# A change to a kernel

A Trainium2 kernel in raw Bass. Each change is traced through the code before it is run; then its result is given, and at the end why.

## The inputs

From the reference program:

~~~python
kernel_name = 'mk_seq_postln_d1_jaxref_r8_6d6125'
~~~

The reference program's inputs, by name, type and shape:

~~~text
L0_attn_x: float32 [16, 512, 128]
L0_attn_w_qkv: float32 [384, 128]
L0_attn_w_proj: float32 [128, 128]
L0_attn_q_norm_w: float32 [8]
L0_attn_k_norm_w: float32 [8]
L0_ffn_w_q: float32 [2048, 128]
L0_ffn_keys: float32 [8, 32, 2, 128]
L0_ffn_expert_down: float32 [1024, 128]
L0_ffn_expert_up: float32 [1024, 128]
L0_ffn_norm_w: float32 [128]
~~~

## The kernel

This version passes the check below. Parts that the changes do not touch are left out, as marked.

~~~python
import concourse.bass as bass
from concourse import mybir
from contextlib import ExitStack
from itertools import islice
class Signal:
    def __init__(self, sem, per_batch, seed=0):
        self.sem, self.per_batch, self.seed = sem, per_batch, seed
    def value(self, b, n):
        assert self.seed + n >= 1 or (isinstance(b, int) and b * self.per_batch + self.seed + n >= 1)
        return b * self.per_batch + (self.seed + n)
def attention_then_peer_layer(nc, x, w_qkv, w_proj, q_norm_w, k_norm_w, w_q, keys, expert_down, expert_up,
                              norm_w, rope_table, out):
# ... lines 13 to 16 left out
    BATCH, T, D = x.shape
    NT = T // P
    NH, HD = 16, 8
    NPAIR = NH // 2
    SLOTS = 8
# ... lines 22 to 31 left out
    UNITS = 5 * 2
    NG = NH // 4
    ctx = ExitStack()
    with ctx:
# ... lines 36 to 57 left out
        xT = sb("xT", [P, T], fp32)
# ... lines 59 to 61 left out
        AT_QK, AT_NORM1, AT_NORM2 = slice(0, NQK), slice(NQK, NQK + 2 * NT), slice(NQK + 2 * NT, NQK + 3 * NT)
# ... lines 63 to 101 left out
        CHUNK = 32
        ROW_OF = [CHUNK * c for c in (0, 1, 2, 3, 4, 5, 2, 3)]
        onehot = sb("onehot", [P, 6 * CHUNK, P], bf16)
# ... lines 105 to 110 left out
        tmp = onehot[:, :, :].rearrange("p t c -> p (t c)").bitcast(fp32)
# ... lines 112 to 137 left out
        def signal(name, per_batch, seed=0):
            return Signal(sem(name), per_batch, seed)
# ... lines 140 to 158 left out
        qk_turned = signal("qk_turned", 2 * NG)
        qT_done = signal("qT_done", NG)
        kT_done = signal("kT_done", NG)
        s_ready = signal("s_ready", NG * UNITS)
        exp_done = signal("exp_done", NG * UNITS)
        pv_done = signal("pv_done", NG, 1)
        oT_done = signal("oT_done", NG, 1)
        rden_done = signal("rden_done", NG)
        o_done = signal("o_done", NG)
# ... lines 168 to 171 left out
        shift2_done = signal("shift2_done", 1)
        xn_ready = signal("xn_ready", 1)
        xn_done = signal("xn_done", 1)
        sims_ready = signal("sims_ready", NT)
        sel_ready = signal("sel_ready", 1)
        hid_ready = signal("hid_ready", NHI)
        sims_done = signal("sims_done", NT)
        topv_done = signal("topv_done", NT)
        top1_done = signal("top1_done", NT, 2)
        i12_done = signal("i12_done", NT)
        cand_done = signal("cand_done", NT, 1)
        fsel_done = signal("fsel_done", NT)
        top2_done = signal("top2_done", NT)
        hotc_done = signal("hotc_done", NT)
        gat_done = signal("gat_done", NT)
        numbers_turned = signal("numbers_turned", NT)
        hid_done = signal("hid_done", NHI, 2)
# ... lines 189 to 194 stand in the diff
        ln2 = signal("ln2", 4, 3 * 4)
        root_steps = signal("root_steps", ROOT_STEPS)
        kept = signal("kept", 1, 1)
        out_ready = signal("out_ready", 1)
        seeded = [out_stored, hid_done, kept, pv_done, oT_done, ln1, dec, ln2, cand_done, top1_done, g_free]
        peak_ready = signal("peak_ready", NT * NH)
        peak_done = signal("peak_done", NT * NH)
        shift_steps = signal("shift_steps", 1 + 4 * NT)
        shift_turned = signal("shift_turned", NT)
        shift_added = signal("shift_added", NT)
        bound_steps = sem("bound_steps")
# ... lines 206 to 218 stand in the diff
        def number(uses, use):
            return [name for name, _ in uses].index(use)
        def wait_read(eng, b, uses, i):
            for s, n in uses[i][1]:
                eng.wait_ge(s.sem, s.value(b, n - s.per_batch if i < 0 else n))
        def a_filled(b, use):
            return a_ready.value(b, number(A_USES, use) + 1)
        def wait_a_empty(eng, b, use):
            wait_read(eng, b, A_USES, number(A_USES, use) - 1)
        def bank_s(use, n):
            return S[S_ORDER.index((use, n)) % 2]
        def wait_s_empty(eng, b, nxt, use, n):
            i = S_ORDER.index((use, n)) - 2
            while i >= 0:
                before, k = S_ORDER[i]
                of = b if before in ("scores", "v") else nxt
                if of is not None:
                    eng.wait_ge(S_READ[before].sem, S_READ[before].value(of, k + 1))
                    return
                i -= 2
            if b is not None:
                last = (qT_done, kT_done)[i + 2]
                eng.wait_ge(last.sem, last.value(b, NG))
        def bank_hid(c):
            return F[c % 2]
        F_XN, F_SEL = F[0], F[1]
        def bank_sims(t):
            return F[(t + 1) % 2]
# ... lines 247 to 255 stand in the diff
        def _(sp):
            loads = [
                (wq_raw, w_q.rearrange("(g p) d -> p g d", p=P)),
                (keys_raw, keys.rearrange("(c h) k s d -> (h k) c s d", c=2)),
                (wqkv_raw, w_qkv.rearrange("(g p) d -> p g d", p=P)),
                (wproj_raw, w_proj),
                (down_raw, expert_down.rearrange("(g p) d -> p g d", p=P)),
                (up[:, :, :], expert_up.rearrange("(g p) d -> p g d", p=P)),
                (normw[:, :], norm_w.rearrange("(p a) -> p a", a=1)),
                (qkw[:, 0, :], q_norm_w.rearrange("(a n) -> a n", a=1).to_broadcast([P, HD])),
                (qkw[:, 1, :], k_norm_w.rearrange("(a n) -> a n", a=1).to_broadcast([P, HD])),
                (rope[:, :, :, :], rope_table.rearrange("(t p) c d -> p t c d", p=P)),
            ]
            for dst, src in loads:
                sp.dma_start(dst, src).then_inc(w_loaded, 16)
            def load_xa(b):
                sp.dma_start(xa[:, :, :], x[b].rearrange("(t p) d -> p t d", p=P)).then_inc(xa_loaded.sem, 16)
# ... lines 273 to 301 left out
        def _(pool):
# ... lines 303 to 313 left out
            for i in range(2):
                rows, own, other = slice(64 * i, 64 * i + 64), slice(NHI * i, NHI * i + NHI), slice(NHI - NHI * i, 2 * NHI - NHI * i)
# ... lines 316 to 320 left out
            def rotate(b, half):
                pool.wait_ge(ms_done.sem, ms_done.value(b, half + 1))
                for i in range(2):
                    for dst, tab in ((qk_a, cosw), (qk_u, sinw)):
                        w = tab[:, 2 * half + i].unsqueeze(2).to_broadcast([P, 2, NH, HD])
                        pool.tensor_tensor(dst[:, half, :, i], qk_r[:, half, :, i], w, ALU.mult)\
                            .then_inc(rope_done.sem, 1)
                pool.wait_ge(rope_done.sem, rope_done.value(b, 4 * half + 4))
                a, u, r = (x[:, half].rearrange("p s t h d -> p (s t h) d") for x in (qk_a, qk_u, qk_r))
                pool.tensor_tensor(r[:, :, 0:4], a[:, :, 0:4], u[:, :, 4:8], ALU.subtract).then_inc(rot_done.sem, 1)
                pool.tensor_tensor(r[:, :, 4:8], a[:, :, 4:8], u[:, :, 0:4], ALU.add).then_inc(rot_done.sem, 1)
# ... lines 332 to 343 left out
            def candidates(b, t):
# ... lines 345 to 354 left out
                for dst, one, two in ((candv, topv[:, t, 0], topv[:, t, 1]), (cande, i12[:, 0], i12[:, 1])):
                    c = dst[:, t % 2]
                    pool.tensor_tensor(c[:, :, 0:8], one[:, :, 0:1].to_broadcast([P, H, 8]), two, ALU.add)
                    pool.tensor_tensor(c[:, :, 8:12], one[:, :, 1:2].to_broadcast([P, H, 4]), two[:, :, 0:4],
                                       ALU.add)
                    pool.tensor_tensor(c[:, :, 12:16].rearrange("p h (a b) -> p h a b", a=2),
                                       one[:, :, 2:4].unsqueeze(3).to_broadcast([P, H, 2, 2]),
                                       two[:, :, 0:2].unsqueeze(2).to_broadcast([P, H, 2, 2]), ALU.add)
                    last = pool.tensor_tensor(c[:, :, 16:20], one[:, :, 4:8],
                                              two[:, :, 0:1].to_broadcast([P, H, 4]), ALU.add)
                last.then_inc(cand_done.sem, 1)
            def gather(b, t):
                pool.wait_ge(hotc_done.sem, hotc_done.value(b, t + 1))
                g = gat[:, t % 2]
                pool.tensor_tensor(g, g, cande[:, t % 2].rearrange("p h c -> p c h").unsqueeze(3)
                                   .to_broadcast([P, NCAND, H, TOPK]), ALU.mult)\
                    .then_inc(gat_done.sem, 1)
            def keep_rows(b):
                pool.wait_ge(ln1.sem, ln1.value(b, ln1.per_batch))
                pool.wait_ge(ln2.sem, ln2.value(b, 1 - ln2.per_batch))
# ... lines 375 to 385 stand in the diff
                    candidates(late, 0)
                if nxt is not None:
                    third_parts(nxt, 0)
                    third_parts(nxt, 1)
                if late is not None:
                    candidates(late, 1)
                    gather(late, 0)
                    candidates(late, 2)
                    gather(late, 1)
                    candidates(late, 3)
                    gather(late, 2)
                    gather(late, 3)
            iteration(None, None, 0)
            iteration(None, None, 1)
            iteration(0, None, 2)
            with pool.Fori(2, BATCH - 1) as b:
# ... lines 402 to 406 left out
        def _(act):
# ... lines 408 to 412 left out
            def similarities(b, t):
                act.wait_ge(sims_ready.sem, sims_ready.value(b, t + 1))
                act.wait_ge(top1_done.sem, top1_done.value(b, t - 1))
                act.activation(sims[:, t % 2].rearrange("p s h k -> p (s h k)"), bank_sims(t)[:, :], ACT.Copy)\
                    .then_inc(sims_done.sem, 1)
# ... lines 418 to 420 left out
            def taken_x(b):
                act.wait_ge(xT_ready.sem, xT_ready.value(b, 1))
                act.activation(xT[:, :], bank_s("xT", 0)[:, :], ACT.Copy).then_inc(xT_done.sem, 1)
            def taken_v(b):
                act.wait_ge(v_ready.sem, v_ready.value(b, 1))
                act.activation(vp[:, :, :, 0:HD], bank_s("v", 0)[:, :].rearrange("p (t h d) -> p t h d", t=NT, h=NH),
                               ACT.Copy).then_inc(v_done.sem, 1)
            def taken_qk(b, half):
                act.wait_ge(qk_ready.sem, qk_ready.value(b, half + 1))
                sides = bank_s("qk", half)[:, :].rearrange("p (t s n) -> p s t n", t=2, s=2)
# ... lines 431 to 438 left out
            def first_parts(b, half):
                st = stack[:, half].rearrange("p s t h c d -> p (s t h) c d")
                r = qk_r[:, half].rearrange("p s t h d -> p (s t h) d").unsqueeze(2)\
                    .to_broadcast([P, 64, 3, HD])
                act.wait_ge(qn_done.sem, qn_done.value(b, half + 1))
                act.activation(st[:, 0:32, 0:3, :], r[:, 0:32], ACT.Copy)
                act.activation(st[:, 32:64, 2:5, :], r[:, 32:64], ACT.Copy).then_inc(first_done.sem, 1)
            def second_parts(b, half):
                st = stack[:, half].rearrange("p s t h c d -> p (s t h) c d")
                u = qk_u[:, half].rearrange("p s t h d -> p (s t h) d").unsqueeze(2)\
                    .to_broadcast([P, 64, 2, HD])
                act.wait_ge(rest_done.sem, rest_done.value(b, half + 1))
                act.activation(st[:, 0:32, 3:6:2, :], u[:, 0:32], ACT.Copy)
                act.activation(st[:, 32:64, 1:6:4, :], u[:, 32:64], ACT.Copy).then_inc(second_done.sem, 1)
            def transposed(b, g):
                pairs = slice(2 * g, 2 * g + 2)
                act.wait_ge(qk_turned.sem, qk_turned.value(b, 2 * g + 1))
                act.activation(qT[:, pairs, :].rearrange("p j (t n) -> p (j t) n", n=P), stacked(bank_s("Q", g)), ACT.Copy)\
                    .then_inc(qT_done.sem, 1)
                act.wait_ge(qk_turned.sem, qk_turned.value(b, 2 * g + 2))
                src = stacked(bank_s("K", g))
                even, odd = (k[:, pairs, :].rearrange("p j (t n) -> p (j t) n", n=P) for k in kT)
                act.activation(even[0:64], src[0:64], ACT.Copy)
                act.activation(odd[64:128], src[64:128], ACT.Copy).then_inc(kT_done.sem, 1)
            def exps(b, g, units):
                act.wait_ge(pv_done.sem, pv_done.value(b, g))
                for u in units:
                    n = g * UNITS + u
                    act.wait_ge(s_ready.sem, s_ready.value(b, n + 1))
                    h = 2 * (u // 5)
                    src = bank_s("scores", n)[:, :]
# ... lines 470 to 472 left out
                    else:
                        h, at = (h + u % 5 // 3, 0 if u % 5 in (0, 3) else 512)
                        dst = prob[:, h, at:at + 512]
                    act.activation(dst, src, ACT.Exp, scale=SCALE).then_inc(exp_done.sem, 1)
            def attended(b, g):
                act.wait_ge(pv_done.sem, pv_done.value(b, g + 1))
                if g:
                    act.wait_ge(a_ready.sem, a_filled(b, f"o{g - 1}"))
                act.activation(oT[:, :], OV[:, :], ACT.Copy).then_inc(oT_done.sem, 1)
            def norm1_rows(b):
                act.wait_ge(shift1_done.sem, shift1_done.value(b, 1))
                act.wait_ge(kept.sem, kept.value(b, 0))
                for t in range(NT):
                    last = act.activation(y_new[:, t, :], r1[:, t, :], ACT.Identity, scale=rs[:, 0, t:t + 1],
                                          bias=shift1[:, t:t + 1])
                last.then_inc(ln1.sem, 1)
            def norm2_rows(b):
                act.wait_ge(shift2_done.sem, shift2_done.value(b, 1))
                for t in range(NT):
                    last = act.activation(r2[:, t, :], r2[:, t, :], ACT.Identity, scale=rs2[:, t:t + 1],
# ... lines 493 to 508 stand in the diff
                            taken_qk(nxt, 1)
                        if late is not None:
                            taken_outputs(late)
# ... lines 512 to 544 stand in the diff
            iteration(2, 1, 0, None, 3)
            with act.Fori(3, BATCH - 1) as b:
                iteration(b, b - 1, b - 2, b - 3, b + 1)
            iteration(BATCH - 1, BATCH - 2, BATCH - 3, BATCH - 4, None)
            iteration(None, BATCH - 1, BATCH - 2, BATCH - 3, None)
            iteration(None, None, BATCH - 1, BATCH - 2, None)
            iteration(None, None, None, BATCH - 1, None)
        @block.tensor
        def _(pe):
            pe.wait_ge(w_loaded, 160)
            pe.wait_ge(const_done, 9)
            raw = ([wqkv_raw[:, g, :] for g in range(3)] + [wproj_raw] + [down_raw[:, g, :] for g in range(8)]
                   + [keys_raw[:, c, s, :] for s in range(2) for c in range(2)])
            for bank, quad in zip((S[0], S[1], OV, A), range(4)):
                for i in range(4):
                    last = nc.tensor.transpose(bank[:, i * P:(i + 1) * P], raw[4 * quad + i], ident[:, :])
                last.then_inc(set_tr, 1)
# ... lines 562 to 571 left out
            def transpose_x(b, last):
                pe.wait_ge(xa_loaded.sem, xa_loaded.value(b, 16))
                wait_s_empty(pe, last, b, "xT", 0)
                for t in range(NT):
                    done = nc.tensor.transpose(bank_s("xT", 0)[:, t * P:(t + 1) * P], xa[:, t, :], ident[:, :])
                done.then_inc(xT_ready.sem, 1)
            def project_v(b, nxt):
                wait_s_empty(pe, b, nxt, "v", 0)
                for t in range(NT):
                    last = nc.tensor.matmul(bank_s("v", 0)[:, t * P:(t + 1) * P], xT[:, t * P:(t + 1) * P],
                                            wqkvT[:, 2 * D:3 * D], start=True, stop=True)
                last.then_inc(v_ready.sem, 1)
            def project_qk(b, half, last):
                if half == 0:
                    pe.wait_ge(xT_done.sem, xT_done.value(b, 1))
                wait_s_empty(pe, last, b, "qk", half)
                for i in range(2):
                    t = 2 * half + i
                    done = nc.tensor.matmul(bank_s("qk", half)[:, 2 * i * D:2 * (i + 1) * D], xT[:, t * P:(t + 1) * P],
                                            wqkvT[:, 0:2 * D], start=True, stop=True)
                done.then_inc(qk_ready.sem, 1)
            def transpose_stack(b, g, last):
                pe.wait_ge(stack_done.sem, stack_done.value(b, 2))
                for side, use in enumerate("QK"):
                    wait_s_empty(pe, last, b, use, g)
                    for j in range(2):
                        for t in range(NT):
                            st = stack[:, t // 2, side, t % 2, 4 * g + 2 * j:4 * g + 2 * j + 2]
                            done = nc.tensor.transpose(stacked(bank_s(use, g))[:, NT * j + t, :],
                                                       st.rearrange("p h c d -> p (h c d)"), ident_b[:, :])
                    done.then_inc(qk_turned.sem, 1)
            def shift_by_maxima(b, last):
                pe.wait_ge(kT_done.sem, kT_done.value(b, NG))
                if last is not None:
                    pe.wait_ge(o_done.sem, o_done.value(last, NG - 1))
# ... lines 607 to 627 left out
            def scores(b, g, units, nxt):
                for u in units:
                    n = g * UNITS + u
                    if u == 0:
                        pe.wait_ge(kT_done.sem, kT_done.value(b, g + 1))
                    wait_s_empty(pe, b, nxt, "scores", n)
                    j = 2 * g + u // 5
                    bank = bank_s("scores", n)
# ... lines 636 to 642 left out
            def attend(b, g):
                pe.wait_ge(exp_done.sem, exp_done.value(b, (g + 1) * UNITS))
                pe.wait_ge(oT_done.sem, oT_done.value(b, g))
                if g == 0:
                    pe.wait_ge(v_done.sem, v_done.value(b, 1))
                for kc in range(NT):
                    for i in range(4):
                        last = nc.tensor.matmul(
                            OV[32 * i:32 * i + HD + 1, kc * P:T], vp[:, kc, 4 * g + i, :],
                            prob[:, i, KC_AT[kc]:KC_AT[kc] + T - kc * P], start=(kc == 0), stop=(kc == NT - 1),
                            skip_group_check=True)
                last.then_inc(pv_done.sem, 1)
            def transpose_o(b, g):
                pe.wait_ge(oT_done.sem, oT_done.value(b, g + 1))
                wait_a_empty(pe, b, f"o{g}")
                for t in range(NT):
                    last = nc.tensor.transpose(A[:, t * P:(t + 1) * P], oT[:, t * P:(t + 1) * P], ident[:, :])
                last.then_inc(a_ready.sem, 1)
            def turn_outputs(b):
                pe.wait_ge(o_done.sem, o_done.value(b, NG))
# ... lines 663 to 699 left out
            def turn_numbers(b, t):
                rows = slice(t % 2 * 64, t % 2 * 64 + 64)
                pe.wait_ge(gat_done.sem, gat_done.value(b, t + 1))
                if t == 0:
                    pe.wait_ge(sims_done.sem, sims_done.value(b, 3))
                for c in range(NCAND):
                    last = nc.tensor.matmul(F_SEL[rows, t // 2 * P:(t // 2 + 1) * P], gat[:, t % 2, c].rearrange("p h k -> p (h k)"),
                                            ident_b[:, :], start=(c == 0), stop=(c == NCAND - 1),
                                            skip_group_check=True)
                last.then_inc(numbers_turned.sem, 1)
            def transpose_selection(b):
                pe.wait_ge(fsel_done.sem, fsel_done.value(b, NT))
                for pair in range(2):
                    two = slice(2 * pair, 2 * pair + 2)
                    last = nc.tensor.transpose(F_SEL[:, (2 + pair) * P:(3 + pair) * P],
                                               fsel[:, two].rearrange("p t h k -> p (t h k)"), ident[:, :])
                last.then_inc(sel_ready.sem, 1)
            def weights(b, part):
                chunk, quarter = part // 4, part % 4
# ... lines 719 to 724 stand in the diff
                        pe.wait_ge(ln2.sem, ln2.value(b, 1 - ln2.per_batch))
                for i in range(8 * quarter, 8 * quarter + 8):
                    t, row = chunk % 4 * CHUNK + i, ROW_OF[chunk] + i
                    for w_part in range(3):
                        last = nc.tensor.matmul(bank[:, 16 * i:16 * i + 16], onehot[:, row, :],
                                                whot[:, t, w_part, :],
                                                start=(w_part == 0), stop=(w_part == 2))
                if quarter == 3:
                    last.then_inc(g_ready.sem, 1)
            def expert_outputs(b, tiles):
                pe.wait_ge(g_free.sem, g_free.value(b, 8))
                for t in tiles:
                    for c in range(NHI):
                        last = nc.tensor.matmul(OUT[:, t * P:(t + 1) * P], hid[:, c, t * P:(t + 1) * P],
# ... lines 739 to 778 stand in the diff
                    if late is not None and step in SIMS_STEPS:
                        project_similarities(late, SIMS_STEPS.index(step))
                    if late is not None and step in NUMBER_STEPS:
# ... lines 782 to 789 stand in the diff
                iteration(None, None, None, None, 0, shifted)
                iteration(0, None, None, None, 1, shifted)
                iteration(1, 0, None, None, 2, shifted)
                iteration(2, 1, 0, None, 3, shifted)
                with nc.Fori(3, BATCH - 1, engines=bass.OrderedEngineSet([pe.engine]), hint_back_edge=True) as b:
                    iteration(b, b - 1, b - 2, b - 3, b + 1, shifted)
                iteration(BATCH - 1, BATCH - 2, BATCH - 3, BATCH - 4, None, shifted)
                iteration(None, BATCH - 1, BATCH - 2, BATCH - 3, None, shifted)
                iteration(None, None, BATCH - 1, BATCH - 2, None, shifted)
                iteration(None, None, None, BATCH - 1, None, shifted)
            with pe.If(far_scores == 0):
                layer(False)
            with pe.If(far_scores != 0):
                layer(True)
        @block.vector
        def _(dve):
# ... lines 806 to 844 left out
            def inverse_root(x, y, t, steps, b, n, beside=()):
                los = iter(beside)
                def step(instruction):
                    instruction.then_inc(steps.sem, 1)
                    for lo in islice(los, 1):
                        one_hot(lo)
                yb = y.bitcast(i32)
                step(dve.tensor_scalar(yb, x.bitcast(i32), 1, None, ALU.logical_shift_right))
                dve.wait_ge(steps.sem, steps.value(b, n + 1))
                step(dve.tensor_scalar(yb, yb, -1.0, float(0x5F3759DF), ALU.mult, ALU.add))
                for k in range(n + 2, n + ROOT_STEPS, 3):
                    dve.wait_ge(steps.sem, steps.value(b, k))
                    step(dve.tensor_tensor(t, x, y, ALU.mult))
                    dve.wait_ge(steps.sem, steps.value(b, k + 1))
                    step(dve.scalar_tensor_tensor(t, t, -0.5, y, ALU.mult, ALU.mult))
                    dve.wait_ge(steps.sem, steps.value(b, k + 2))
                    step(dve.scalar_tensor_tensor(y, t, 1.5, y, ALU.add, ALU.mult))
                dve.wait_ge(steps.sem, steps.value(b, n + ROOT_STEPS))
            def squares_summed(b):
                for half in range(2):
                    dve.wait_ge(sq_done.sem, sq_done.value(b, half + 1))
                    dve.tensor_reduce(qk_ms[:, 64 * half:64 * half + 64],
                                      qk_a[:, half].rearrange("p s t h d -> p (s t h) d"), AX.X, ALU.add)\
                        .then_inc(ms_done.sem, 1)
                dve.wait_ge(ms_done.sem, ms_done.value(b, 2))
                dve.tensor_scalar(qk_ms[:, AT_QK], qk_ms[:, AT_QK], HD * RMS_EPS, None, ALU.add)\
                    .then_inc(qsum_done.sem, 1)
            def roots(turn, cols, beside):
                inverse_root(qk_ms[:, cols], qk_rs[:, cols], qk_t[:, cols], root_steps, turn, ROOT_STEPS, beside)
# ... lines 874 to 878 left out
            def shift_by_maxima(b):
# ... lines 880 to 887 left out
                for t in range(NT):
# ... lines 889 to 891 left out
                    first, second, third = (shift[:, :, SLOTS - 2, i] for i in range(3))
                    dve.tensor_scalar(first, peak[:, t, :], -1.0, None, ALU.mult).then_inc(shift_steps.sem, 1)
                    dve.wait_ge(shift_steps.sem, shift_steps.value(b, 2 + 4 * t))
                    dve.scalar_tensor_tensor(peak_rest[:, t, :], peak[:, t, :], -1.0, first, ALU.mult,
# ... lines 896 to 923 left out
            def norm1_moments(b):
                dve.wait_ge(a_ready.sem, a_filled(b, "proj"))
                dve.wait_ge(xr_loaded.sem, xr_loaded.value(b, 16))
                dve.tensor_tensor(r1[:, :, :].rearrange("p t d -> p (t d)"), A[:, :],
                                  xr[:, :, :].rearrange("p t d -> p (t d)"), ALU.add).then_inc(ln1.sem, 1)
                moments(r1, 0, ln1, b)
                dve.tensor_scalar(var[:, 0, :], mv[0][:, :, 1], LN_EPS, None, ALU.add)
                dve.tensor_scalar(var[:, 1, :], mv[0][:, :, 1], 1.0 + RMS_EPS, RMS_EPS * LN_EPS,
                                  ALU.mult, ALU.add).then_inc(ln1.sem, 1)
                dve.wait_ge(ln1.sem, ln1.value(b, 4))
# ... lines 934 to 952 left out
            def top_keys(b, t):
                dve.wait_ge(sims_done.sem, sims_done.value(b, t + 1))
                pass_wait(dve)
                for s in range(2):
                    for h in range(H):
                        last = dve.max(out=topv[:, t, s, h, :], in_=sims[:, t % 2, s, h, :])
                last.then_inc(topv_done.sem, 1)
                dve.wait_ge(topv_done.sem, topv_done.value(b, t + 1))
                pass_wait(dve)
                for s in range(2):
                    for h in range(H):
                        last = dve.max_index(topi[:, t, s, h, :], topv[:, t, s, h, :], sims[:, t % 2, s, h, :])
                last.then_inc(top1_done.sem, 1)
            def top_pairs(b, t):
# ... lines 967 to 982 left out
                dve.tensor_tensor(gat[:, t % 2], psel[:, t % 2].unsqueeze(1).to_broadcast(dims),
                                  cand_no[:, :, :].unsqueeze(2).to_broadcast(dims), ALU.is_equal)\
# ... lines 985 to 991 left out
                w0, w1, w2 = (pairs(wpart[:, i]) for i in range(3))
                rest = wrest[:, :, :].rearrange("p a t -> p (a t)")
                dve.wait_ge(sel_ready.sem, sel_ready.value(b, 1))
                dve.tensor_copy(pairs(eint[:, :, :, :]), twice(e))
                dve.tensor_scalar(w0, twice(w), 0.0, None, ALU.max).then_inc(dec.sem, 1)
                dve.wait_ge(dec.sem, dec.value(b, 1))
                dve.tensor_scalar(flat(elo[:, :, :, :]), flat(eint[:, :, :, :]), P - 1, None, ALU.bitwise_and)
                dve.tensor_scalar(flat(ehi[:, :, :, :]), flat(eint[:, :, :, :]), NEXP - P, None, ALU.bitwise_and)
                dve.scalar_tensor_tensor(rest, w, 0.0, w0[:, :, 0], ALU.max, ALU.subtract)\
                    .then_inc(dec.sem, 1)
                dve.wait_ge(dec.sem, dec.value(b, 2))
                dve.tensor_copy(w1, twice(rest)).then_inc(dec.sem, 1)
                dve.wait_ge(dec.sem, dec.value(b, 3))
                dve.tensor_tensor(w2, twice(rest), w1, ALU.subtract).then_inc(dec.sem, 1)
            def one_hot(n):
                pair, t, row = n // 16, n % 16 * 8, ROW_OF[n // 4] + n % 4 * 8
# ... lines 1008 to 1015 stand in the diff
            def weighted_one_hots(b, quarter):
                pair, t0 = quarter // 2, quarter % 2 * 64
                dims = [P, 64, NHI, 2]
                if quarter == 0:
                    dve.wait_ge(dec.sem, dec.value(b, 4))
                else:
                    dve.wait_ge(hot_done.sem, hot_done.value(b, quarter))
                hi = hi_no[:, :].rearrange("p (c i) -> p c i", i=2).unsqueeze(1).to_broadcast(dims)
                hot = hot_hi[:, :, :].rearrange("p t (c i) -> p t c i", i=2)
                dve.tensor_tensor(hot, hi, ehi[:, pair, t0:t0 + 64].unsqueeze(2).to_broadcast(dims),
                                  ALU.is_equal).then_inc(hi_done.sem, 1)
                dve.wait_ge(hi_done.sem, hi_done.value(b, quarter + 1))
                if quarter >= 2:
                    dve.wait_ge(g_ready.sem, g_ready.value(b, 2 * quarter - 2))
                for part in range(3):
                    last = dve.tensor_tensor(whot[:, t0:t0 + 64, part, :].rearrange("p t (c i) -> p t c i", i=2), hot,
                                             wpart[:, part, pair, t0:t0 + 64].unsqueeze(2).to_broadcast(dims),
                                             ALU.mult)
                last.then_inc(hot_done.sem, 1)
            def apply_weights(b, chunk):
                if chunk == 0:
                    dve.wait_ge(hid_done.sem, hid_done.value(b, NHI))
                dve.wait_ge(g_ready.sem, g_ready.value(b, chunk + 1))
                pair, t0 = chunk // 4, chunk % 4 * 32
                h = hid[:, :, :].rearrange("p c (a s t) -> p a s c t", a=2, s=2)[:, pair, :, :, t0:t0 + 32]
                g = G[chunk % 2][:, :].rearrange("p (t s c) -> p s c t", s=2, c=NHI)
                dve.tensor_tensor(h, g, h, ALU.mult).then_inc(g_free.sem, 1)
            def iteration(turn, b, late, older, oldest, nxt, shifted):
# ... lines 1044 to 1062 stand in the diff
                    dve.wait_ge(ln2.sem, ln2.value(oldest, 4))
# ... lines 1064 to 1116 stand in the diff
                    one_hots(range(8))
                    weighted_one_hots(late, 0)
                if nxt is not None and shifted:
                    shift_by_maxima(nxt)
            def layer(shifted):
                iteration(-1, None, None, None, None, 0, shifted)
                iteration(0, 0, None, None, None, 1, shifted)
                iteration(1, 1, 0, None, None, 2, shifted)
                iteration(2, 2, 1, 0, None, 3, shifted)
                with nc.Fori(3, BATCH - 1, engines=bass.OrderedEngineSet([dve.engine]), hint_back_edge=True) as b:
                    iteration(b, b, b - 1, b - 2, b - 3, b + 1, shifted)
                iteration(BATCH - 1, BATCH - 1, BATCH - 2, BATCH - 3, BATCH - 4, None, shifted)
                iteration(BATCH, None, BATCH - 1, BATCH - 2, BATCH - 3, None, shifted)
                iteration(BATCH + 1, None, None, BATCH - 1, BATCH - 2, None, shifted)
                iteration(BATCH + 2, None, None, None, BATCH - 1, None, shifted)
            with dve.If(far_scores == 0):
                layer(False)
# ... lines 1134 to 1155 left out
~~~

## The check

Each version is built for the chip and then run in the instruction-level simulator with its race detector on. The run must end, and the outputs must be finite and agree with the reference within bounds. A version can fail by a data race, a semaphore race, a deadlock, NaN or inf, wrong values, a read of memory that it has not written, or a refusal by the build. The simulator fills memory that was never written with NaN and refuses most reads of bytes that still belong to an earlier tile.

## Change 1, to the kernel above

~~~diff
--- before.py
+++ after.py
@@ -189,6 +189,7 @@
         dec = signal("dec", 4, 4)
         hi_done = signal("hi_done", 4)
         hot_done = signal("hot_done", 4)
+        rows_done = signal("rows_done", 1)
         g_ready = signal("g_ready", 8)
         g_free = signal("g_free", 8, 2)
         ffn_ready = signal("ffn_ready", NT)
@@ -206,13 +207,13 @@
         A_USES = [(f"o{g}", [(o_done, g + 1)]) for g in range(NG)]
         A_USES += [("oTn", [(oTn_done, 1)]), ("proj", [(ln1, 1)])]
         S_ORDER = [("scores", n) for n in range(NG * UNITS)]
-        QK_STEPS = [25, 29, 33, 39]
+        QK_STEPS = [21, 27, 31, 39]
         for g in reversed(range(NG)):
             at = S_ORDER.index(("scores", QK_STEPS[g])) + 1
             S_ORDER[at:at] = [("Q", g), ("K", g)]
-        for step, two in ((3, [("qk", 0), ("qk", 1)]), (1, [("v", 0), ("xT", 0)])):
-            at = S_ORDER.index(("scores", step)) + 1
-            S_ORDER[at:at] = two
+        at = S_ORDER.index(("scores", 3)) + 1
+        S_ORDER[at:at] = [("qk", 0), ("qk", 1)]
+        S_ORDER[0:0] = [("v", 0), ("xT", 0)]
         S_READ = {"scores": exp_done, "v": v_done, "xT": xT_done, "qk": sq_done, "Q": qT_done, "K": kT_done}
         def pass_wait(eng):
             eng.sem_inc(waits_passed, 1)
@@ -247,9 +248,9 @@
         OUT = G[1]
         SCORES = [[(0, 0, 0)], [(0, 1, 0), (0, 3, 384)], [(0, 2, 0), (1, 2, 256)],
                   [(1, 0, 0)], [(1, 1, 0), (1, 3, 384)]]
-        SIMS_STEPS = [9, 11, 17, 21]
-        NUMBER_STEPS = [22, 27, 32, 35]
-        SELECTION_STEP = 36
+        SIMS_STEPS = [8, 9, 13, 15]
+        NUMBER_STEPS = [20, 26, 34, 35]
+        SELECTION_STEP = 35
         WEIGHT_STEPS = [n for n in range(5, 39) if n not in (21, 31)]
         block = ctx.enter_context(nc.Block())
         @block.sync
@@ -375,11 +376,12 @@
                 pass_wait(pool)
                 pool.tensor_copy(y[:, :, :], y_new[:, :, :]).then_inc(kept.sem, 1)
             def iteration(late, older, nxt):
+                if nxt is not None:
+                    rotate(nxt, 0)
+                    rotate(nxt, 1)
                 if older is not None:
                     keep_rows(older)
                 if nxt is not None:
-                    rotate(nxt, 0)
-                    rotate(nxt, 1)
                     rests(nxt, 0)
                     rests(nxt, 1)
                 if late is not None:
@@ -493,16 +495,15 @@
                                           bias=shift2[:, t:t + 1])
                 last.then_inc(out_ready.sem, 1)
             def iteration(b, late, older, oldest, nxt):
+                if late is not None:
+                    attended(late, NG - 1)
+                if b is not None:
+                    taken_v(b)
+                if nxt is not None:
+                    taken_x(nxt)
                 for n in range(NG * UNITS):
                     if b is not None:
                         exps(b, n // UNITS, [n % UNITS])
-                    if n == 1:
-                        if late is not None:
-                            attended(late, NG - 1)
-                        if b is not None:
-                            taken_v(b)
-                        if nxt is not None:
-                            taken_x(nxt)
                     if n == 3:
                         if nxt is not None:
                             taken_qk(nxt, 0)
@@ -512,33 +513,30 @@
                     if n == 4 and older is not None:
                         for c in range(NHI):
                             hidden(older, c)
-                    if n == 9 and late is not None:
+                    if n == 7 and late is not None:
                         normed(late)
+                    if late is not None and n in (8, 9):
+                        similarities(late, n - 8)
+                    if nxt is not None and n == 9:
+                        first_parts(nxt, 0)
+                        first_parts(nxt, 1)
                     if n == 10:
                         if late is not None:
-                            similarities(late, 0)
                             norm1_rows(late)
                         if oldest is not None:
                             norm2_rows(oldest)
-                    if n == 12:
-                        if b is not None:
-                            attended(b, 0)
-                        if late is not None:
-                            similarities(late, 1)
-                    if nxt is not None and n in (13, 14):
-                        first_parts(nxt, n - 13)
-                    if nxt is not None and n in (16, 17):
-                        second_parts(nxt, n - 16)
-                    if n == 19 and late is not None:
-                        similarities(late, 2)
+                    if n == 12 and b is not None:
+                        attended(b, 0)
+                    if nxt is not None and n in (14, 15):
+                        second_parts(nxt, n - 14)
+                    if late is not None and n in (14, 17):
+                        similarities(late, 2 + (n - 14) // 3)
+                    if nxt is not None and n in QK_STEPS:
+                        transposed(nxt, QK_STEPS.index(n))
                     if n == 22 and b is not None:
                         attended(b, 1)
-                    if n == 23 and late is not None:
-                        similarities(late, 3)
                     if n == 32 and b is not None:
                         attended(b, 2)
-                    if nxt is not None and n in QK_STEPS:
-                        transposed(nxt, QK_STEPS.index(n))
             iteration(None, None, None, None, 0)
             iteration(0, None, None, None, 1)
             iteration(1, 0, None, None, 2)
@@ -719,6 +717,8 @@
                 pair, bank = chunk // 4, G[chunk % 2]
                 if part % 8 == 0:
                     pe.wait_ge(hot_done.sem, hot_done.value(b, part // 8 + 1))
+                if part == 28:
+                    pe.wait_ge(rows_done.sem, rows_done.value(b, 1))
                 if quarter == 0:
                     pe.wait_ge(g_free.sem, g_free.value(b, chunk - 1))
                     if chunk == 1:
@@ -739,40 +739,40 @@
                                                 up[:, c, :], start=(c == 0), stop=(c == NHI - 1))
                     last.then_inc(ffn_ready.sem, 1)
             def iteration(b, late, older, oldest, nxt, shifted):
+                if late is not None:
+                    attend(late, NG - 1)
+                if b is not None:
+                    project_v(b, nxt)
+                if nxt is not None:
+                    transpose_x(nxt, b)
                 for step in range(NG * UNITS):
                     g, u = step // UNITS, step % UNITS
                     if b is not None:
                         scores(b, g, [u], nxt)
-                        if u == 1 and g:
-                            attend(b, g - 1)
-                    if step == 1:
-                        if late is not None:
-                            attend(late, NG - 1)
-                        if b is not None:
-                            project_v(b, nxt)
-                        if nxt is not None:
-                            transpose_x(nxt, b)
-                    if step == 2:
-                        if oldest is not None:
-                            expert_outputs(oldest, range(2))
-                        if late is not None:
-                            transpose_o(late, NG - 1)
+                    if step == 1 and late is not None:
+                        transpose_o(late, NG - 1)
                     if step == 3:
                         if nxt is not None:
                             project_qk(nxt, 0, b)
                             project_qk(nxt, 1, b)
-                        if oldest is not None:
-                            expert_outputs(oldest, range(2, NT))
                         if late is not None:
                             turn_outputs(late)
                     if step == 4:
+                        if oldest is not None:
+                            expert_outputs(oldest, range(2))
                         if late is not None:
                             project_out(late)
+                        if oldest is not None:
+                            expert_outputs(oldest, range(2, NT))
                         if older is not None:
                             hidden_products(older)
+                    if nxt is not None and step in QK_STEPS:
+                        transpose_stack(nxt, QK_STEPS.index(step), b)
+                    if b is not None and u == 1 and g:
+                        attend(b, g - 1)
                     if older is not None and step in WEIGHT_STEPS:
                         weights(older, WEIGHT_STEPS.index(step))
-                    if step == 8 and late is not None:
+                    if step == 7 and late is not None:
                         transpose_yi(late)
                     if b is not None and u == 3 and g:
                         transpose_o(b, g - 1)
@@ -782,8 +782,6 @@
                         turn_numbers(late, NUMBER_STEPS.index(step))
                     if late is not None and step == SELECTION_STEP:
                         transpose_selection(late)
-                    if nxt is not None and step in QK_STEPS:
-                        transpose_stack(nxt, QK_STEPS.index(step), b)
                 if nxt is not None and shifted:
                     shift_by_maxima(nxt, b)
             def layer(shifted):
@@ -1008,8 +1006,8 @@
                 dims = [P, 8, P // 2, 2]
                 lo = lo_no[:, :].rearrange("p (c i) -> p c i", i=2).unsqueeze(1).to_broadcast(dims)
                 e = elo[:, pair, t:t + 8, :].unsqueeze(2).to_broadcast(dims)
-                dve.tensor_tensor(onehot[:, row:row + 8, :].rearrange("p t (c i) -> p t c i", i=2), lo, e,
-                                  ALU.is_equal)
+                return dve.tensor_tensor(onehot[:, row:row + 8, :].rearrange("p t (c i) -> p t c i", i=2), lo, e,
+                                         ALU.is_equal)
             def one_hots(ns):
                 for n in ns:
                     one_hot(n)
@@ -1044,19 +1042,19 @@
                 hot = (lambda first, last: range(first, last)) if older is not None else (lambda first, last: ())
                 if oldest is not None:
                     apply_weights(oldest, 7)
-                one_hots(hot(8, 14))
+                one_hots(hot(8, 10))
                 if late is not None:
                     normalise_o(late, NG - 1)
+                one_hots(hot(10, 14))
+                if nxt is not None:
+                    squares_summed(nxt)
                 one_hots(hot(14, 16))
                 if older is not None:
                     weighted_one_hots(older, 1)
+                if late is not None:
+                    norm1_moments(late)
                 if oldest is not None:
                     norm2(oldest)
-                one_hots(hot(16, 20))
-                if nxt is not None:
-                    squares_summed(nxt)
-                if late is not None:
-                    norm1_moments(late)
                 if nxt is not None:
                     dve.wait_ge(qsum_done.sem, qsum_done.value(nxt, 1))
                 if oldest is not None:
@@ -1064,53 +1062,57 @@
                 first = AT_QK if nxt is not None else AT_NORM1 if late is not None else AT_NORM2
                 last = AT_NORM2 if oldest is not None else AT_NORM1 if late is not None else AT_QK
                 if nxt is not None or late is not None or oldest is not None:
-                    roots(turn, slice(first.start, last.stop), hot(20, 24))
+                    roots(turn, slice(first.start, last.stop), hot(16, 20))
                 else:
-                    one_hots(hot(20, 24))
+                    one_hots(hot(16, 20))
                 if late is not None:
                     norm1(late)
                 if oldest is not None:
                     norm2_shift(oldest)
-                if older is not None:
-                    apply_weights(older, 0)
                 if nxt is not None:
                     normalise(nxt, 0)
                     normalise(nxt, 1)
+                one_hots(hot(20, 23))
+                if older is not None:
+                    apply_weights(older, 0)
+                one_hots(hot(23, 24))
                 if late is not None:
                     top_keys(late, 0)
+                    top_keys(late, 1)
                 if older is not None:
                     apply_weights(older, 1)
-                    weighted_one_hots(older, 2)
                 if b is not None:
                     normalise_o(b, 0)
                 if late is not None:
-                    top_keys(late, 1)
                     top_pairs(late, 0)
                 if older is not None:
+                    weighted_one_hots(older, 2)
                     apply_weights(older, 2)
-                one_hots(hot(24, 28))
                 if late is not None:
                     top_keys(late, 2)
                     top_pairs(late, 1)
                 if older is not None:
                     apply_weights(older, 3)
-                one_hots(hot(28, 32))
+                one_hots(hot(24, 28))
+                if late is not None:
+                    top_keys(late, 3)
                 if older is not None:
                     weighted_one_hots(older, 3)
                 if b is not None:
                     normalise_o(b, 1)
-                if late is not None:
-                    top_keys(late, 3)
+                if older is not None:
+                    apply_weights(older, 4)
+                if late is not None:
                     top_pairs(late, 2)
                 if older is not None:
-                    apply_weights(older, 4)
+                    apply_weights(older, 5)
                 if late is not None:
                     top_pairs(late, 3)
-                if older is not None:
-                    apply_weights(older, 5)
                 if b is not None:
                     normalise_o(b, 2)
                 if older is not None:
+                    one_hots(range(28, 31))
+                    one_hot(31).then_inc(rows_done.sem, 1)
                     apply_weights(older, 6)
                 if late is not None:
                     decode(late)
~~~

### Trace

1. The diff, in order.
- Signals: new `rows_done`, one per batch, no seed.
- `QK_STEPS` becomes [21, 27, 31, 39]. In `S_ORDER`, ("v", 0) and ("xT", 0) move to the front; this decides which S bank each use gets and what it waits for.
- `SIMS_STEPS`, `NUMBER_STEPS`, `SELECTION_STEP`: new step numbers for F banks.
- Pool: `rotate` goes before `keep_rows`.
- ACT: `attended(late, 3)`, `taken_v`, `taken_x` go before the step loop; `normed`, `similarities`, `first_parts`, `second_parts` move; `transposed` goes before `attended(b, 1)` and `attended(b, 2)`.
- PE `weights`: part 28 waits for `rows_done`.
- PE `iteration`: `attend(late, 3)`, `project_v`, `transpose_x` go to the front; `expert_outputs`, `transpose_o` and `transpose_yi` move; `transpose_stack` goes before `attend(b, g - 1)`.
- DVE: `one_hot` returns its instruction; calls are reordered; rows 28 to 31 are made late, and the last increments `rows_done`.

2. `S_ORDER` by hand. Indices: v 0, xT 1, scores 0 to 3 at 2 to 5, qk 6 and 7, scores 4 at 8, so scores 21 at 25, Q0 26, K0 27, scores 22 at 28. The list has 52 entries and ends with scores 39 at 49, Q3 at 50, K3 at 51. Does v in S[0] wait for its last user? `i = -2`, so `last = (qT_done, kT_done)[i + 2]` is `qT_done.value(b, NG)`: Q3, in S[0], was read. xT takes `kT_done` for K3, in S[1]. Both parities match. Closed.

3. Can `taken_x(nxt)` overwrite `xT` while `project_v(b)` reads it? `taken_x` waits for `xT_ready`, which the last transpose of `transpose_x(nxt, b)` increments. The Trainium skill (TensorE page) states that matmuls start and complete in program order, and `project_v` is issued ahead of `transpose_x`. Closed by that order. The same order covers `vp`: `attend(late, NG - 1)` precedes `project_v(b, nxt)`, whose `v_ready` gates `taken_v`.

4. Does the new front of the loop close a cycle? PE: `attend(late, 3)` needs `exp_done.value(late, 40)`, from the previous trip's exps, and `oT_done.value(late, 3)`, from `attended(b, 2)` at n = 32 of that trip. `project_v` then needs only reads of Q3. ACT: `attended(late, 3)` needs that attend and a_filled "o2", issued by PE at step 33 of the previous trip. Scores 0 then needs `v_done`, which ACT gives before its exps. No cycle here.

5. The first trip, `iteration(None, ..., 0)`: scores are skipped, so transpose_stack's walk back finds no score to wait for: for Q0 it goes back past qk0 with `of = nxt`, an `sq_done` wait, which precedes the stack anyway. That trip shows no fault in the printed lines. The left-out body of `stacked`, `rests` and `normalise` does not bear on it.

6. The second trip, `iteration(0, None, None, None, 1)`: b = 0, nxt = 1. Suspicion: can step 21 issue `transpose_stack` ahead of `attend(b, 1)`? Step 21 gives g = 2, u = 1, so both conditions hold in the same step. PE order is now `scores(b, 2, [1])`, `transpose_stack(nxt, 0, b)`, then `attend(b, g - 1)` = `attend(0, 1)`.
- Scores 20, index 24, waits for scores 18: exp_done 19. Scores 21, index 25, waits for scores 19: exp_done 20. Both belong to exps of group 1.
- Q0, index 26: `i = 24`, ("scores", 20), `of = b` = 0 since the call passes `last` = 0 as the helper's `b`. The wait is `exp_done.value(0, 21)` = 21.
- So PE needs the exp of unit n = 20 before it goes on to `attend(0, 1)`.

7. Who gives exp_done 21? ACT at n = 20 runs `exps(0, 2, [0])`, whose first line is `act.wait_ge(pv_done.sem, pv_done.value(b, g))`. With per_batch 4 and seed 1 that is 0 + 1 + 2 = 3. The increments are the seed 1, `attend(0, 0)` at PE step 11 giving 2, and `attend(0, 1)` giving 3. Check of the seed: `attended(0, 0)` waits for value(0, 1) = 2, which is seed plus one attend, so the count is consistent.

8. Therefore ACT stands at n = 20 on pv_done >= 3 with pv_done at 2, and PE stands in `transpose_stack` on exp_done >= 21 with exp_done at 20. Could some other instruction raise either? In the printed code pv_done is raised, past its seed, only by the last matmul of `attend`, and exp_done only by `exps`. Could PE issue later work past the wait? Its LDWEIGHTS pull-ahead does not carry a later matmul past an earlier one. In the old code QK_STEPS[0] was 25 and `transpose_stack` ended the step, so `attend(b, 1)` at step 21 preceded it; the new pair of edits, earlier step and earlier place, makes the cycle.

9. The other QK steps. Step 27: u = 7, `attend(b, 1)` would already be issued; no cycle. Step 31: u = 1, g = 3; Q2 follows scores 31, so it waits for scores 30, exp_done 31, whose `exps(b, 3, [0])` waits for `attend(b, 2)`, issued after: the same cycle. Step 39: u = 9, no cycle.

10. `rows_done`: `one_hot(31).then_inc(rows_done.sem, 1)` gives one per older batch, and part 28, first of chunk 7, waits for value(b, 1). Parts 28 to 31 are the only readers of chunk 7's rows 96 to 127 (`ROW_OF[7]` = 96). These rows are shared with chunk 3, whose reads end by `g_ready` 4; `apply_weights(b, 3)` waits for that on DVE before rows 28 to 31 are written. Closed, and only reached with `older` set, on a later trip than the stall.

11. Weighing: the cycle between PE and ACT at step 21 of batch 0 rests on fixed queue orders and semaphore counts, so it holds on every schedule and comes before any trip in which the reordered late, older and oldest work overlaps. Whichever branch of `far_scores` is taken, the step loop is the same. A later fault in the reordered DVE code could not be met first. The forecast is a hang with PE waiting on exp_done 21 and ACT on pv_done 3.

Verdict before the run: it deadlocks (chance of passing: 2 in 100).

### Result

The version deadlocked.

~~~text
DeadlockException: Deadlock detected!
simulate(): machine quiescent with 58 timeline(s) still parked — deadlock:
  core 0 I-16840: parked on SemWait { wait: SyncWait { sync_type: semaphore, id: 111, ant_name: Some("a_ready"), wait_mode: sem_ge_imm, wait_value: Some(2), wait_reg: None }, receive_overhead_ns: 7 }
  core 0 I-207: parked on SemWait { wait: SyncWait { sync_type: semaphore, id: 118, ant_name: Some("ms_done"), wait_mode: sem_ge_imm, wait_value: Some(5), wait_reg: None }, receive_overhead_ns: 35 }
[cut]
~~~

## Trying a fix

Steps 6 to 9 already found it. The printed waits agree: `a_ready` 2 is batch 0's `o1`, which follows `attend(0, 1)`; `ms_done` 5 is likely Pool ahead at `rotate(2, 0)`. The message is cut before PE's wait. A repair must issue each due `attend` before `transpose_stack`, at steps 21 and 31.

~~~diff
--- before.py
+++ after.py
@@ -767,8 +767,8 @@
                         if older is not None:
                             hidden_products(older)
+                    if b is not None and u == 1 and g:
+                        attend(b, g - 1)
                     if nxt is not None and step in QK_STEPS:
                         transpose_stack(nxt, QK_STEPS.index(step), b)
-                    if b is not None and u == 1 and g:
-                        attend(b, g - 1)
                     if older is not None and step in WEIGHT_STEPS:
                         weights(older, WEIGHT_STEPS.index(step))
~~~

At step 21 `attend(b, 1)` needs only exps through 19 and `attended(b, 0)`. Its `pv_done` 3 releases exps 20 and 21, whose counts free the banks of Q0 and K0. Step 31 closes alike through `attend(b, 2)`. `S_ORDER` keeps its order and no count changes. The hand count of weights, numbers and rows shows no further cycle; what remains is a race in left-out bodies, first reached when late, older and oldest work overlaps. Chance of passing: 85 in 100.

The patched version passed the check.

The run confirms that the patched order ends, with no race reported and values in bounds; the patched version was not run on a chip. The patch cures the fault and gives up only the new place of `transpose_stack` ahead of a due `attend`, at steps 21 and 31. No run tested step 31 alone. "A repair must" is too strong for those steps: with `QK_STEPS[0]` at 22, `attend(b, 1)` at step 21 would already precede it.

## Why change 1 failed

The rule is in `wait_s_empty`: a bank is free once the use two places earlier in `S_ORDER` has been read. Where that use is a score of group g, its exp first waits for `attend(b, g - 1)` (for g = 0, `attend(late, NG - 1)`), so PE has to issue that attend before the bank wait.

In the original kernel `QK_STEPS[0]` was 25, `QK_STEPS[2]` was 33 and `transpose_stack` closed the step, so the attends of steps 21 and 31 came first. The code decides: two fixed-order queues wait on each other, so a chip would hang too (not run).

The trace in hindsight. Steps 6 to 8 decided it; their counts recompute. Step 5 is false in "it goes back past qk0": for Q0 the walk goes 24, 22, ... 6, where ("qk", 0) has `of = nxt`, so it waits on `sq_done` there and returns. Step 5 also rested on left-out bodies when it said that this wait precedes the stack; the first trip likely did not stall, since `ms_done` 5 fits a later one. Step 9's second cycle, at step 31, is right by the code but was never reached; the patched version lacks it, since `attend(b, 2)` now comes first there. The deadlock settled nothing about step 10's `rows_done`; the patched version keeps it and passed. Steps 1 and 10 are false where they speak of "rows 28 to 31": 28 to 31 are the numbers of `one_hot` calls, each of which writes 8 rows, and together they write rows 96 to 127 of `onehot`.

To carry over. When a step list or the order of calls within a step changes, compute for each moved bank wait which exp it needs, and check that the `attend` which that exp's group waits for is issued earlier on PE.
